# A change to a kernel

A Trainium2 kernel in raw Bass. Each change is traced through the code before it is run; then its result is given, and at the end why.

## The inputs

From the reference program:

~~~python
kernel_name = 'mk_recurrent_d1_jaxref_r2_9564ea'
_drawn_inputs = setup_inputs
def setup_inputs(seed: int=0):
    np.random.seed(seed)
    _w = jnp.asarray
    def _L0_attn_setup():
        import jax, jax.numpy as jnp
        import numpy as np
        D_MODEL = 1024
        N_HEADS = 16
        HEAD_DIM = D_MODEL // N_HEADS
        SCALE = HEAD_DIM ** (-0.5)
        key = jax.random.key(seed)
        ks = jax.random.split(key, 9)
        B, L, D = (4, 2048, D_MODEL)
        s = 1.0 / np.sqrt(D)
        inp = {'x': jax.random.normal(ks[0], (B, L, D), dtype=jnp.float32)}
        inp['Wq'] = jax.random.normal(ks[1], (D, D), dtype=jnp.float32) * s
        inp['bq'] = jnp.zeros((D,), dtype=jnp.float32)
        inp['Wk'] = jax.random.normal(ks[2], (D, D), dtype=jnp.float32) * s
        inp['bk'] = jnp.zeros((D,), dtype=jnp.float32)
        inp['Wv'] = jax.random.normal(ks[3], (D, D), dtype=jnp.float32) * s
        inp['bv'] = jnp.zeros((D,), dtype=jnp.float32)
        inp['Wo'] = jax.random.normal(ks[4], (D, D), dtype=jnp.float32) * s
        inp['bo'] = jnp.zeros((D,), dtype=jnp.float32)
        return inp
    _L0_attn_in = _L0_attn_setup()
    def _L0_ffn_setup():
        import jax, jax.numpy as jnp
        import numpy as np
        E = 8
        K = 2
        CAP = 256
        H = 1024
        F = 4096
        key = jax.random.key(seed)
        ks = jax.random.split(key, 6)
        inp = {'hidden_states': jax.random.normal(ks[0], (2, 512, H), jnp.float32), 'router_w': jax.random.normal(ks[1], (E, H), jnp.float32) * (0.01 / np.sqrt(H)), 'w1': jax.random.normal(ks[2], (F, H), jnp.float32) * (1.0 / np.sqrt(H)), 'b1': jax.random.normal(ks[3], (F,), jnp.float32) * 0.01, 'w2': jax.random.normal(ks[4], (H, F), jnp.float32) * (1.0 / np.sqrt(F)), 'b2': jax.random.normal(ks[5], (H,), jnp.float32) * 0.01}
        return inp
    _L0_ffn_in = _L0_ffn_setup()
    _d = {'L0_attn_x': _L0_attn_in['x'], 'L0_attn_Wq': _L0_attn_in['Wq'], 'L0_attn_bq': _L0_attn_in['bq'], 'L0_attn_Wk': _L0_attn_in['Wk'], 'L0_attn_bk': _L0_attn_in['bk'], 'L0_attn_Wv': _L0_attn_in['Wv'], 'L0_attn_bv': _L0_attn_in['bv'], 'L0_attn_Wo': _L0_attn_in['Wo'], 'L0_attn_bo': _L0_attn_in['bo'], 'L0_ffn_router_w': _L0_ffn_in['router_w'], 'L0_ffn_w1': _L0_ffn_in['w1'], 'L0_ffn_b1': _L0_ffn_in['b1'], 'L0_ffn_w2': _L0_ffn_in['w2'], 'L0_ffn_b2': _L0_ffn_in['b2']}
    _x0 = _d['L0_attn_x']
    _d['L0_attn_x'] = jax.random.normal(jax.random.fold_in(jax.random.key(seed), 1), (4, 1024, 1024), dtype=_x0.dtype)
    del _x0
    return _d
def setup_inputs(seed=0):
    import zlib
    import numpy as np
    out = dict(_drawn_inputs(seed))
    spreads = {'L0_attn_bq': (0.0, 0.432),
     'L0_attn_bk': (0.0, 0.333),
     'L0_attn_bv': (0.0, 0.1),
     'L0_attn_bo': (0.0, 2.0)}
    factors = {'L0_ffn_b1': 8.0, 'L0_ffn_b2': 8.0}
    for name, (base, spread) in spreads.items():
        noise = np.random.default_rng([zlib.crc32(name.encode()), seed]).standard_normal(out[name].shape)
        drawn = base * np.exp(spread * noise) if base else spread * noise
        out[name] = jnp.asarray(drawn.astype(out[name].dtype))
    for name, factor in factors.items():
        out[name] = (out[name] * factor).astype(out[name].dtype)
    return out
~~~

## The kernel

This version passes the check below. Parts that the changes do not touch are left out, as marked.

~~~python
from contextlib import ExitStack
import numpy as np
import concourse.bass as bass
from concourse import mybir
F32 = mybir.dt.float32
F16 = mybir.dt.float16
I32 = mybir.dt.int32
U32 = mybir.dt.uint32
ALU = mybir.AluOpType
ACT = mybir.ActivationFunctionType
AX = mybir.AxisListType
ds = bass.ds
P = 128
TOKENS, D, F = 4096, 1024, 4096
# ... lines 15 to 23 left out
SLOTS = EXPERTS * CAPACITY
SLOT_TILES = SLOTS // P
BLOCK = 512
# ... lines 27 to 29 left out
GF = 512
ATT_GROUPS, FFN_GROUPS = D // GF, F // GF
GROUPS = ATT_GROUPS + FFN_GROUPS
# ... lines 33 to 43 left out
A_OF = {1: "11", 2: "12", 3: "S4", 4: "22", 5: "S1", 6: "S2", 7: "S3"}
B_OF = {1: "11", 2: "21", 3: "22", 4: "T4", 5: "T1", 6: "T2", 7: "T3"}
A_NAMES = ("11", "12", "S2", "S1", "S4", "S3", "22")
# ... lines 47 to 64 left out
def build(nc, x, x_t, w_kv, router, w_up, w_down, b_k, b_v, b_q, b_o, b_1, b_2, out):
# ... lines 66 to 76 left out
    with ExitStack() as ctx:
# ... lines 78 to 84 left out
        def part(at, n):
            at += 16
            return arena[:, at * 1024:at * 1024 + n * 1024]
# ... lines 88 to 127 left out
        UP_AT = {"11": 0, "12": 1, "22": 2, "S1": 0, "S4": 1, "S2": 2, "S3": 3}
# ... lines 129 to 133 left out
        def stored(eng, units):
            for u in range(3):
                last = [i for i in range(units) if i % 3 == u][-1:]
                for i in last:
                    eng.wait_ge(sum_stored[u], 16 * (i // 3 + 1))
        G_STAGE = {"11": 0, "12": 1, "S4": 1, "22": 2, "21": 3, "S3": 3, "S2": 4, "S1": 5}
# ... lines 140 to 150 left out
        def table(at, name_dims, **dims):
            n = int(np.prod(list(dims.values())))
            at += 1024 * CH
            return xnT_f[:, at:at + n].rearrange(name_dims, **dims)
# ... lines 155 to 177 left out
        before = xnT_f[:, 13568:13568 + P // 2].bitcast(F16)
# ... lines 179 to 242 left out
        x_filled = sem("x_filled")
        sums_done, sums_stored = sem("sums_done"), sem("sums_stored")
        xsum_done, xsum_hi, xsum_lo = sem("xsum_done"), sem("xsum_hi"), sem("xsum_lo")
        x11_saved, xraw_saved, xsum_saved = sem("x11_saved"), sem("xraw_saved"), sem("xsum_saved")
        x_loaded = [sem(f"x_loaded{j}") for j in range(7)]
        up_loaded, down_loaded = [sem(f"up_loaded{u}") for u in range(US)], [sem(f"down_loaded{u}") for u in range(DS)]
        up_hi, down_hi = sem("up_hi"), sem("down_hi")
        up_w, down_w = [sem(f"up_w{j}") for j in range(7)], [sem(f"down_w{j}") for j in range(7)]
        up_saved, down_saved = [sem(f"up_saved{j}") for j in range(7)], [sem(f"down_saved{j}") for j in range(7)]
        up_done, copy_ready, quad_sum, hidden = sem("up_done"), sem("copy_ready"), sem("quad_sum"), sem("hidden")
        kvq_loaded = [sem(f"kvq_loaded{f}") for f in range(KQ)]
        phi_ready, ctx_ready = sem("phi_ready"), sem("ctx_ready")
        g_sum, g_hi, g_lo = sem("g_sum"), sem("g_hi"), sem("g_lo")
        down_done, down_added = sem("down_done"), sem("down_added")
        row_loaded, s_stored = sem("row_loaded"), sem("s_stored")
        copied = sem("copied")
        gate_ready, fin_ready = sem("gate_ready"), sem("fin_ready")
        fs_loaded = [sem(f"fs_loaded{i}") for i in range(HALF_TILES)]
        fin_stored = [sem(f"fin_stored{i}") for i in range(PAIRS)]
        block = ctx.enter_context(nc.Block())
        INV_XW = 1.0 / (XS * WS)
        INV_XM = 1.0 / (XS * WM)
        def is_attention(n):
            return n % GROUPS >= FFN_GROUPS
        def attention_quad(k):
            return 4 * (k // (2 * GROUPS)) + k % (2 * GROUPS) - 2 * FFN_GROUPS
        def in_line(k):
            return k % 2 == 1 or k // 2 % GROUPS == 0
        def made(k):
            return ("11", "22", "12", "S2", "S1", "S4", "S3") if in_line(k) else DOWN_A_ORDER
        DOWN_A_ORDER = tuple(DOWN_A)
        def made_count(k, name):
            return 7 * k + made(k).index(name) + 1
        def ended_before(k):
            return k - 1 if k % (2 * GROUPS) and (k % 2 == 0 or k % (2 * GROUPS) == 1) else None
        def f_chunk(k, name):
            w = k // 2 % GROUPS
            w = w if w < FFN_GROUPS else w - FFN_GROUPS
            return 4 * w + 2 * (name[1] == "2") + k % 2
        def slots(k, name):
            at = (k // (2 * GROUPS)) * 2 * BLOCK + (name[0] == "2") * BLOCK
            return slice(at, at + BLOCK)
        def downs_under(n):
            if n % GROUPS == GROUPS - 2:
                return {3: (0,), 4: (1,), 5: (2,), 6: (3,)}
            return {3: (0,), 5: (1,)}
        def downs_in(k):
            if k == 0:
                return 0, (0, 1)
            if k % 2 and k < 2 * GROUPS:
                return (k - 1) // 2, {2 * GROUPS - 1: (4, 5, 6), 2 * GROUPS - 3: ()}.get(k, (2, 3))
            if k == 2 * GROUPS - 2:
# ... lines 295 to 301 stand in the diff
            return 14 * LAST + 14 * (t // 2) + 2 * j + t % 2
        LAST_TILES = (0, 1, 4, 5, 2, 3, 6, 7)
        def chain_bank(k):
            return out_bank(k % 2)
        def other_bank(k):
            return out_bank(1 - k % 2)
        P7_BANK, P4_BANK = out_bank(2), out_bank(3)
        def scores(u):
            return bank[2][0:EXPERTS + 1, u * BLOCK:(u + 1) * BLOCK]
        def by_token(u):
            n = (BLOCK // P) * (EXPERTS + 1)
            return bank[0][:, u * BLOCK:u * BLOCK + n].rearrange("p (t e) -> p t e", e=EXPERTS + 1)
        TRANSPOSED, KEPT = (bank[1], bank[3]), (bank[2], bank[3])
        def all_chunks(pair):
            return pair[:, :].rearrange("p (c t) -> p c t", c=CH)
        WKV_BEHIND = ((), (), (0,), (1, 2), (3, 4), (5, 6, 7, 8), (9, 10, 11), (12, 13, 14, 15))
        def read_selected(copy, u, s, pair, at, signal):
            c = slice(4 * (s % 2), 4 * (s % 2) + 4)
            both = bank[pair][:, :].rearrange("p (c w t) -> p c w t", c=4, w=2)
            copy(xT[u][:, s // 2, c, :], both[:, :, 0, :])
            copy(xnT[:, s // 2, c, at], both[:, :, 1, :]).then_inc(signal, 1)
        @block.sync
        def _(sp):
            sp.dma_start(rw_f[:, :, 0:EXPERTS], router).then_inc(router_loaded, 16)
            def load_xt(b, half):
                if b >= 2:
                    sp.wait_ge(scores_done if half else xt_half, b - 1)
                c = slice(CH // 2 * half, CH // 2 * (half + 1))
                sp.dma_start(xt_in[b % 2][:, c, :], x_t[b][:, c, :]).then_inc((xt_late if half else xt_loaded)[b % 2], 16)
            def load_wkv(q):
                if q >= WL:
                    sp.wait_ge(wkv_ready, q - WL + 1)
                sp.dma_start(kv_stage[q], w_kv[q]).then_inc(wkv_loaded[q % WL], 16)
            sp.dma_start(xt_in[0][:, 0:2, :], x_t[0][:, 0:2, :]).then_inc(xt_first, 16)
            sp.dma_start(xt_in[0][:, 2:4, :], x_t[0][:, 2:4, :]).then_inc(xt_loaded[0], 16)
            load_xt(0, 1)
            load_xt(1, 0)
            load_xt(1, 1)
            for u in range(2):
                sp.dma_start(x_in[u], x_tiles[u]).then_inc(kx_loaded[u], 16)
            load_wkv(0)
            for b, weights in ((2, (1, 2)), (3, (3, 4)), (4, (5, 6)), (5, (7, 8)), (6, (9, 10, 11)), (7, (12, 13, 14, 15))):
                for half in range(2):
                    load_xt(b, half)
                    for q in weights[half::2]:
                        load_wkv(q)
            sp.wait_ge(wkv_ready, SOON + 1)
            sp.dma_start(bk_row, b_k.to_broadcast((P, D))).then_inc(rows_loaded, 16)
            sp.wait_ge(wkv_ready, SOON + 2)
            sp.dma_start(bv_row, b_v.to_broadcast((P, D))).then_inc(v_row_loaded, 16)
            sp.dma_start(bq_c[:, :], b_q).then_inc(biases_loaded, 16)
            sp.dma_start(b1_c[:, :], b_1).then_inc(biases_loaded, 16)
# ... lines 354 to 357 left out
            def tile(t, u):
# ... lines 359 to 361 left out
                at = sp.value_load(start_i[0:1, ds(t, 1)], min_val=0, max_val=SLOTS)
# ... lines 363 to 366 left out
                sp.dma_start(win_dram[:, :, ds(at, P)], window[u]).then_inc(win_stored, 16)
# ... lines 368 to 396 left out
            def save_down(n, products):
                for j in products:
                    sp.wait_ge(down_w[j], 16 * (n + 1))
                    sp.dma_start(down_dram[n, j], down_ring[:, j]).then_inc(down_saved[j], 16)
                    if 7 * n + j + DS < 7 * GROUPS:
                        load_down_op(7 * n + j + DS)
# ... lines 403 to 418 left out
            sp.wait_ge(stage_act, 4 * pairs + 2)
            sp.wait_ge(stage_dve, 6 * pairs + 2)
            for c, at, n in ((0, 0, BLOCK), (4, 0, 2 * BLOCK)):
                for h in (HI, LO):
                    sp.dma_start(xraw_dram[c // 4][:, h, :, 0:n], xnT[:, h, c:c + 4, 2 * BLOCK + at:2 * BLOCK + at + n])\
                      .then_inc(xraw_saved if c else x11_saved, 16)
            sp.wait_ge(sums_done, 1)
            last = 2 * pairs
            at = sp.value_load(start_i[0:1, ds(last, 1)], min_val=0, max_val=SLOTS)
            sp.wait_ge(win_ready, last + 2)
            sp.wait_ge(win_stored, 16 * last + 32)
            apart(sp)
            sp.dma_start(win_dram[:, :, ds(at, P)], window[0]).then_inc(sums_stored, 16)
            load_up_op(US - 1)
            save_up(0, range(7))
            def save_x_sum(i, name):
                sp.wait_ge(xsum_lo, 16)
                sp.dma_start(xop_dram[X_NAMES.index(name)], t_stage[:, i]).then_inc(xsum_saved, 16)
            for d in range(DS):
                load_down_op(d)
            save_up(1, range(5))
            save_x_sum(0, "T1")
            save_down(0, (0,))
            save_up(1, (5,))
            save_down(0, (1,))
            save_up(1, (6,))
            save_x_sum(1, "T3")
            save_up(2, range(5))
            save_x_sum(2, "T4")
            save_down(0, (2,))
            save_up(2, (5,))
            save_down(0, (3,))
            save_up(2, (6,))
            save_x_sum(3, "T2")
            load_row(b_2)
            save_down(0, (4, 5, 6))
            for n in range(GROUPS - 1):
                for j in range(7):
                    save_up(2 * n + 3, (j,))
                    save_down(n + 1, downs_under(n).get(j, ()))
                if n == 0:
                    sp.wait_ge(down_added, 10)
                    load_row(b_o)
                if n == GROUPS - 3:
                    save_up(2 * n + 4, range(7))
                    save_down(n + 1, (2, 3, 4, 5, 6))
                elif n < GROUPS - 2:
                    save_up(2 * n + 4, (0, 1, 2))
                    save_down(n + 1, (2,))
                    save_up(2 * n + 4, (3, 4, 5))
                    save_down(n + 1, (3,))
# ... lines 470 to 476 stand in the diff
                    sp.wait_ge(xsum_saved, 64)
                    sp.wait_ge(x11_saved, 32)
                    sp.wait_ge(xraw_saved, 32)
                name = B_OF[UP[j]]
                c, s = X_AT[name]
                for h in (HI, LO):
                    src = (xop_dram[X_NAMES.index(name), :, h] if name[0] == "T"
                           else xraw_dram[c // 4][:, h, :, s:s + BLOCK])
# ... lines 485 to 490 stand in the diff
            load_row(b_2)
            for j in range(7):
                sp.wait_ge(down_saved[j], 16 * GROUPS)
            load_down(GROUPS)
            n0, k0 = GROUPS, 2 * GROUPS
            load_up(k0 + 1)
            load_up(k0 + 2)
            for n in range(n0, STEPS):
                if n < STEPS - 1:
                    load_up(2 * n + 3)
                    load_down(n + 1)
                    if n == n0:
                        load_row(b_o)
                    if n < STEPS - 2:
                        load_up(2 * n + 4)
                else:
                    sp.wait_ge(up_done, 7 * QUADS)
                    sp.wait_ge(s_stored, 128)
                    load_s(1, range(PAIRS))
            for i in range(HALF_TILES):
                sp.wait_ge(fs_loaded[i], 32)
        @block.gpsimd
        def _(pool):
            ch = Chain(pool, pool_consts)
            nc.gpsimd.memset(ones[:, :], 1.0)
            nc.gpsimd.memset(ones_f, 1.0)
            nc.gpsimd.memset(rw_f[:, :, EXPERTS:EXPERTS + 1], 1.0)
            nc.gpsimd.memset(zero_c[:, :], 0.0)
            nc.gpsimd.memset(nident[:, :], 0.0)
            nc.gpsimd.memset(rstd_t[:, :], 0.0)
            nc.gpsimd.memset(rank[:, TILES:TILES + 2], 0.0)
            nc.gpsimd.memset(rank_kept[:, TILES:TILES + 2], -1.0)
            nc.gpsimd.memset(run_mask[:, :, :], 1.0)
            nc.gpsimd.memset(go_on[:, :], 1.0)
            nc.gpsimd.iota(iota_i, [[1, P]], base=0, channel_multiplier=0)
            nc.gpsimd.iota(meta[:, :, 0], [[P, TILES]], base=0, channel_multiplier=1)
            nc.gpsimd.memset(meta_s[:, :, 0], NO_ROW)
            nc.gpsimd.memset(meta_s[:, :, 1], 0)
            ch.link(nc.gpsimd.memset(ident[:, :], 0.0))
            for t in range(0, TILES + 2, SEQ_TILES):
                nc.gpsimd.memset(go_on[:, t:t + 1], 0.0)
            nc.gpsimd.memset(run_mask[:, :, 0:1], 0.0)
            nc.gpsimd.affine_select(out=before[:, :], in_=ones[:, :], pattern=[[1, P]], compare_op=ALU.is_gt,
                                    fill=0.0, base=0, channel_multiplier=-1)
            ch.link(nc.gpsimd.affine_select(out=ident[:, :], in_=ident[:, :], pattern=[[-1, P]],
                                            compare_op=ALU.not_equal, fill=1.0, base=0,
                                            channel_multiplier=1))
            nc.gpsimd.affine_select(out=nident[:, :], in_=nident[:, :], pattern=[[-1, P]],
                                    compare_op=ALU.not_equal, fill=-1.0, base=0, channel_multiplier=1)
            for u in range(2):
                last = nc.gpsimd.tensor_copy(select[u][:, 0, :], ident[:, :])
            last.then_inc(const_ready, 1)
# ... lines 543 to 597 left out
            for i, n in enumerate((0, 1, 2, 3, 4, 5, 6, 8)):
                if n > FFN_GROUPS - 1:
                    save_s(FFN_GROUPS - 1, FIRST_SUMS + LAST_SUMS)
# ... lines 601 to 625 left out
            save_s(GROUPS + FFN_GROUPS - 1, FIRST_SUMS + LAST_SUMS)
# ... lines 627 to 635 left out
        def _(act):
# ... lines 637 to 669 left out
            with act.Fori(0, tails) as n:
                at = nc.s_assert_within(kept + n * P, 0, SLOTS)
                apart(act)
                act.dma_start(win_dram[:, :, ds(at, P)], zeros).then_inc(tail_stored, 16)
            def zero_columns():
                with act.Fori(0, tails) as n:
                    at = nc.s_assert_within(kept + n * P, 0, SLOTS)
                    for h in (HI, LO):
                        copy(xnT[:, h, 0:4, ds(at, P)], zero_c[:, :].unsqueeze(2).to_broadcast((P, 4, P)))
                copy(act_scratch[:, :], zero_c[:, :]).then_inc(x_filled, 1)
                act.wait_ge(x_filled, 1)
            def tile(t, u, first=False):
# ... lines 682 to 689 left out
                at = act.value_load(start_i[0:1, ds(t + 2, 1)], min_val=0, max_val=SLOTS)
                for s in (0, 2):
                    act.wait_ge(stage_done, 5 * t + 4 + 1 + s + 1)
                    apart(act)
                    read_selected(copy, 1 - u, s, 2 + (u + 1 + s) % 2, ds(at, P), stage_act)
# ... lines 695 to 729 left out
            def high_down(n, j):
                d = 7 * n + j
                act.wait_ge(down_loaded[d % DS], 16 * (d // DS + 1))
                if n:
                    act.wait_ge(down_done, 28 * (n - 1) + 4 * j + 4)
                    act.wait_ge(down_saved[j], 16 * n)
                elif j == 4:
                    stored(act, len(UNITS))
                nc.scalar.activation(down_ring[:, j, :, HI, :], down_stage[d % DS].rearrange("p (c n) -> p c n", c=2),
                                     ACT.Copy, scale=WM).then_inc(down_hi, 1)
# ... lines 740 to 754 left out
            KVQS = [(k, i) for k in range(QUADS) if is_attention(k // 2) for i in range(4)]
# ... lines 756 to 763 left out
            def value(k, i):
                name = VALUES[i]
                if name == "21":
                    act.wait_ge(up_done, 7 * k + UP.index(3) + 1)
                    if k:
                        act.wait_ge(g_lo, made_count(k - 1, "S3"))
# ... lines 770 to 774 left out
                if is_attention(k // 2):
                    a = 4 * attention_quad(k) + i
                    to = ("S2", "S1")[i % 2]
# ... lines 778 to 786 left out
                    if a % KVQ_HALF and ahead // KVQ_HALF == a // KVQ_HALF:
                        load_kvq(ahead)
                else:
                    nc.scalar.activation(g_block(name), src, ACT.Gelu, bias=b1_c[:, col:col + 1], scale=INV_XM)\
                      .then_inc(hidden, 1)
            def high_g(k, name):
                n = k // 2
                if name[0] == "S":
                    act.wait_ge(g_sum, 4 * k + ("S3", "S2", "S4", "S1").index(name) + 1)
                elif is_attention(n):
                    act.wait_ge(ctx_ready, 4 * attention_quad(k) + VALUES.index(name) + 1)
                else:
                    act.wait_ge(hidden, 4 * k + VALUES.index(name) + 1)
                if n:
                    act.wait_ge(down_done, 28 * n if in_line(k) else 28 * (n - 1) + 4 * DOWN_A.index(name) + 4)
                nc.scalar.activation(g_ops[:, A_NAMES.index(name), k % 2, HI, :], g_block(name), ACT.Copy,
                                     scale=CS if is_attention(n) else HS).then_inc(g_hi, 1)
            def gate(half, i):
                act.wait_ge(meta_loaded, 16)
                act.wait_ge(fs_loaded[i], 16 * (half + 1))
                nc.scalar.activation(fs(i, half), fs(i, half), ACT.Silu,
                                     scale=meta_s[:, HALF_TILES * half + i, 1:2].bitcast(F32)).then_inc(gate_ready, 1)
            def gate_weights():
                act.wait_ge(scaled, 1)
                nc.scalar.activation(logits[:, :, :], logits[:, :, :], ACT.Exp)
                nc.scalar.activation(prob[:, :, :], prob[:, :, :], ACT.Exp).then_inc(probs_ready, 1)
            for i in range(16):
                high_x_sum(i)
                if i == 1:
                    gate_weights()
            act.wait_ge(x11_saved, 32)
            for i in range(16, 32):
                if i == 24:
                    act.wait_ge(xraw_saved, 32)
                high_x_sum(i)
                if i >= 20 and i % 2 == 0 and i < 30:
                    high_up(0, (i - 20) // 2)
            act.wait_ge(xsum_done, 32)
            for j in (5, 6):
                high_up(0, j)
            def quad(k):
                half, e = k // (2 * GROUPS), ended_before(k)
                ups = half == 0 and (k == 0 or k % 2 == 1 and k < 2 * GROUPS - 1)
                m, downs = downs_in(k)
                keep_p1(k)
                finishing = k == 2 * GROUPS + 1
                if finishing:
                    for i in range(PAIRS):
                        gate(0, i)
                    keep_p16(k)
                if e is not None:
                    for name in ("S2", "S1", "S4", "S3"):
# ... lines 839 to 845 stand in the diff
                value(k, 0)
                if ups:
                    high_up(k + 1, 1)
                if not before and not finishing:
                    keep_p16(k)
                if ups:
                    high_up(k + 1, 2)
                for j in downs[:-3]:
                    high_down(m, j)
                if in_line(k):
                    high_g(k, "11")
                if ups:
                    high_up(k + 1, 3)
                keep_p165(k)
                for j in downs[-3:-2]:
                    high_down(m, j)
                value(k, 1)
                if ups:
# ... lines 864 to 870 stand in the diff
                    high_up(k + 1, 5)
                if late:
                    value(k, 3)
                if in_line(k):
# ... lines 875 to 881 stand in the diff
                if k == 2 * GROUPS + 2:
                    for i in range(PAIRS, HALF_TILES):
                        gate(0, i)
                if k % (2 * GROUPS) == 2 * FFN_GROUPS - 2:
                    if half == 0:
                        act.wait_ge(sums_stored, 16)
                        act.wait_ge(xsum_done, 24)
                        act.wait_ge(meta_ready, 1)
                    for a in range(KQ):
                        load_kvq(KVQ_HALF * half + a)
            def down(n):
                half = n // GROUPS
                last = n % GROUPS == GROUPS - 1
# ... lines 895 to 907 stand in the diff
                        for i in downs_under(n).get(j, ()):
                            high_down(n + 1, i)
            for half in range(HALVES):
                n0 = half * GROUPS
                quad(2 * n0)
                quad(2 * n0 + 1)
                for n in range(n0, n0 + GROUPS):
                    if n < n0 + GROUPS - 1:
                        quad(2 * n + 2)
                    down(n)
                    if n < n0 + GROUPS - 1:
                        quad(2 * n + 3)
            for i in LAST_TILES:
                gate(1, i)
        @block.vector
        def _(dve):
            scratch = [small[:, 0, n:n + 1] for n in range(TILES)]
            for i, (s, n) in enumerate(((logits_read, 2), (proj_read, 4), (win_stored, 32), (tail_stored, 16),
                         (kv_ready, 2), (stage_dve, 2))):
                nc.vector.memset(scratch[i], 0.0).then_inc(s, n)
            dve.wait_ge(const_ready, 1)
            nc.vector.tensor_copy(iota[:, :], iota_i)
            nc.vector.tensor_copy(ident_f, ident[:, 0:EXPERTS + 1]).then_inc(ident_ready, 1)
            own = Chain(dve, dve_route)
            dve.wait_ge(sums_w_done, 1)
            own.link(nc.vector.tensor_scalar(rw_sum[:, :], bank[3][:, 0:EXPERTS], -1.0 / D, None, ALU.mult))
            def stats_x(u, n, loaded):
                dve.wait_ge(kx_loaded[u], loaded)
                for half in range(2):
                    ins = nc.vector.bn_stats(bn[u][:, half, :], x_in[u][:, half * 512:(half + 1) * 512])
                ins.then_inc(stats_ready, 1)
                dve.wait_ge(stats_ready, n)
                apart(dve)
                nc.vector.bn_aggr(mv[u][:, :], bn[u][:, :, :].rearrange("p a b -> p (a b)")).then_inc(var_ready, 1)
                v, h, a, y = (root[u][:, i:i + 1] for i in range(4))
                dve.wait_ge(var_ready, n)
                apart(dve)
                nc.vector.tensor_scalar(v, mv[u][:, 1:2], EPS, None, ALU.add).then_inc(root_step, 1)
                dve.wait_ge(root_step, 8 * n - 7)
                apart(dve)
                nc.vector.tensor_scalar(h, v, -0.5, None, ALU.mult).then_inc(root_step, 1)
                nc.vector.tensor_scalar(y.bitcast(I32), v.bitcast(I32), -0.5, 1597463007.0, ALU.mult, ALU.add)\
                  .then_inc(root_step, 1)
                for i in range(3):
                    dve.wait_ge(root_step, 8 * n - 5 + 2 * i)
                    apart(dve)
                    nc.vector.scalar_tensor_tensor(a, y, h, y, ALU.mult, ALU.mult).then_inc(root_step, 1)
                    dve.wait_ge(root_step, 8 * n - 4 + 2 * i)
                    apart(dve)
                    last = i == 2
                    nc.vector.scalar_tensor_tensor(rstd[u][:, :] if last else y, a, 1.5, y, ALU.add, ALU.mult)\
                      .then_inc(rstd_ready if last else root_step, 1)
# ... lines 960 to 1070 left out
            def zero_columns():
# ... lines 1072 to 1074 left out
                with dve.Fori(0, tails) as n:
                    at = nc.s_assert_within(kept + n * P, 0, SLOTS)
                    for h in (HI, LO):
                        nc.vector.tensor_copy(xnT[:, h, 4:8, ds(at, P)],
# ... lines 1079 to 1094 left out
            def tile(t, u, g, first=False):
# ... lines 1096 to 1100 left out
                def read_odd(s):
                    dve.wait_ge(stage_done, 5 * t + 4 + 1 + s + 1)
                    read_selected(nc.vector.tensor_copy, 1 - u, s, 2 + (u + 1 + s) % 2, ds(at, P), stage_dve)
                read_k(0)
                sums(u, t, 5 * t + 4)
                at = dve.value_load(start_i[0:1, ds(t + 2, 1)], min_val=0, max_val=SLOTS)
# ... lines 1107 to 1158 left out
            last = 2 * pairs
            sums(0, last, 10 * pairs + 4)
# ... lines 1161 to 1172 left out
            def low_down(n, j):
                d = 7 * n + j
                dve.wait_ge(down_hi, d + 1)
                nc.vector.scalar_tensor_tensor(down_ring[:, j, :, LO, :], down_stage[d % DS].rearrange("p (c n) -> p c n", c=2),
                                               WM, down_ring[:, j, :, HI, :], ALU.mult, ALU.subtract).then_inc(down_w[j], 16)
# ... lines 1178 to 1202 left out
            def p167(k):
                dve.wait_ge(up_done, 7 * k + UP.index(7) + 1)
                dve.wait_ge(copy_ready, 3 * k + 2)
                if k:
                    dve.wait_ge(g_lo, made_count(k - 1, "S4"))
# ... lines 1208 to 1215 left out
            def phi(k, i):
                v = g_block(VALUES[i])
                dve.wait_ge(hidden, 4 * k + i + 1)
                nc.vector.scalar_tensor_tensor(v, g_block(("S2", "S1")[i % 2]), 1.0, v, ALU.min, ALU.add).then_inc(phi_ready, 1)
# ... lines 1220 to 1226 left out
            def context(k, i):
                if is_attention(k // 2):
                    phi(k, i)
                    times_sums(k, i)
            def value_ready(k, name):
                i = VALUES.index(name) + 1
                if is_attention(k // 2):
# ... lines 1234 to 1236 left out
            def s3(k):
                value_ready(k, "21")
                nc.vector.tensor_tensor(g_block("S3"), g_block("11"), g_block("21"), ALU.subtract).then_inc(g_sum, 1)
            def s2(k):
                dve.wait_ge(g_sum, 4 * k + 1)
                nc.vector.tensor_tensor(g_block("S2"), g_block("22"), g_block("S3"), ALU.subtract).then_inc(g_sum, 1)
            def s4(k):
                dve.wait_ge(g_sum, 4 * k + 2)
                dve.wait_ge(g_lo, made_count(k, "12"))
                nc.vector.tensor_tensor(g_block("S4"), g_block("12"), g_block("S2"), ALU.subtract).then_inc(g_sum, 1)
            def s1(k):
                nc.vector.tensor_tensor(g_block("S1"), g_block("S2"), g_block("11"), ALU.add).then_inc(g_sum, 1)
            def low_g(k, name):
                dve.wait_ge(g_hi, made_count(k, name))
                to = g_ops[:, A_NAMES.index(name), k % 2, :, :]
                nc.vector.scalar_tensor_tensor(to[:, LO, :], g_block(name), CS if is_attention(k // 2) else HS,
                                               to[:, HI, :], ALU.mult, ALU.subtract).then_inc(g_lo, 1)
            def add_down(n, j, h):
                dve.wait_ge(down_done, 28 * n + 4 * j + 2 * h + 2)
                half, w, c = n // GROUPS, n % GROUPS, DOWN_INTO[j]
                to = acc[:, 2 * h:2 * h + 2, c, :]
                src = bank[2 + h][:, :].rearrange("p (t e) -> p t e", t=2)
                if w in (0, FFN_GROUPS) and j in (0, 2, 3, 4):
                    if w:
                        dve.wait_ge(s_stored, 64 * half + 64)
                    elif half == 0:
                        dve.wait_ge(xsum_saved, 64)
                    else:
                        dve.wait_ge(fin_ready, PAIRS if c < 2 else HALF_TILES)
                    dve.wait_ge(row_loaded, 32 * half + (32 if w else 16))
                    scale = 1.0 / ((CS if w else HS) * WM)
                    bias = b_row[:, (c % 2) * BLOCK:(c % 2 + 1) * BLOCK].unsqueeze(1).to_broadcast((P, 2, BLOCK))
                    ins = nc.vector.scalar_tensor_tensor(to, src, scale, bias, ALU.mult, ALU.add)
                else:
                    dve.wait_ge(down_added, 14 * n + 2 * j + h - 1)
                    scale = 1.0 / ((CS if is_attention(n) else HS) * WM)
                    ins = nc.vector.scalar_tensor_tensor(to, src, scale, to, ALU.mult, ALU.add)
                ins.then_inc(down_added, 1)
            def last_add(j, t):
                dve.wait_ge(down_done, 14 * LAST + last_at(j, t) + 1)
                dve.wait_ge(down_added, last_at(j, t) - 1 if j else 14 * LAST)
                to = acc[:, t, DOWN_INTO[j], :]
                nc.vector.scalar_tensor_tensor(to, bank[2 + t // 2][:, (t % 2) * BLOCK:(t % 2 + 1) * BLOCK], 1.0 / (CS * WM),
                                               to, ALU.mult, ALU.add).then_inc(down_added, 1)
            def result(half, i):
                if half:
                    dve.wait_ge(gate_ready, HALF_TILES + LAST_TILES.index(i) + 1)
                    dve.wait_ge(down_added, last_at(6 if i >= PAIRS else 4, i % PAIRS) + 1)
                else:
                    dve.wait_ge(gate_ready, i + 1)
                    dve.wait_ge(down_added, 14 * (GROUPS - 1) + (14 if i >= PAIRS else 10))
                row = acc[:, i % PAIRS, 2 * (i // PAIRS):2 * (i // PAIRS) + 2, :].rearrange("p c e -> p (c e)")
                nc.vector.tensor_tensor(fs(i, half), fs(i, half), row, ALU.mult).then_inc(fin_ready, 1)
            def quad(k):
# ... lines 1291 to 1297 stand in the diff
                    s4(e)
                    s1(e)
                    low_g(e, "S2")
                    low_g(e, "S1")
                c11(k)
                if e is not None:
                    low_g(e, "S4")
                    low_g(e, "S3")
                if ups:
                    low_up(k + 1, 0)
                context(k, 0)
                if ups:
                    low_up(k + 1, 1)
                p167(k)
                finishing = k == 2 * GROUPS + 1
                if finishing:
                    result(0, 0)
                if ups:
                    low_up(k + 1, 2)
                for j in downs[:-3]:
                    low_down(m, j)
                if in_line(k):
                    low_g(k, "11")
                if ups:
                    low_up(k + 1, 3)
                c22(k)
                if finishing:
                    result(0, 1)
                for j in downs[-3:-2]:
                    low_down(m, j)
                context(k, 1)
                if ups:
                    low_up(k + 1, 4)
                c21(k)
                if finishing:
# ... lines 1333 to 1339 stand in the diff
                    low_up(k + 1, 5)
                if not last:
                    context(k, 3)
                if finishing:
# ... lines 1344 to 1350 stand in the diff
            def down(n):
                half = n // GROUPS
                last = n % GROUPS == GROUPS - 1
                k = 2 * n + 2
                ups = half == 0 and not last
                for j in range(7):
                    add_down(n, j, 0)
                    low = {3: (0, 1), 4: (2, 3), 5: (4,), 6: (5,)}.get(j, ()) if n == GROUPS else (j - 1,) if j else ()
                    for i in () if last else low:
                        low_g(k, DOWN_A[i])
                        if i == 0:
                            s4(k)
                            s1(k)
                    add_down(n, j, 1)
# ... lines 1365 to 1372 stand in the diff
                    if ups:
                        low_up(2 * n + 3, j)
                        for i in downs_under(n).get(j, ()):
                            low_down(n + 1, i)
                if not last:
                    low_g(k, DOWN_A[6])
            def last_down(n):
                half, e = n // GROUPS, 2 * n + 1
                phi(e, 3)
                for at in range(14):
                    if half:
                        j, h = at % 7, at // 7
# ... lines 1385 to 1390 stand in the diff
                        if at == 0:
# ... lines 1392 to 1408 stand in the diff
            for half in range(HALVES):
                n0 = half * GROUPS
                quad(2 * n0)
                quad(2 * n0 + 1)
                for n in range(n0, n0 + GROUPS):
                    if n < n0 + GROUPS - 1:
                        quad(2 * n + 2)
                        down(n)
                        quad(2 * n + 3)
                    else:
                        last_down(n)
        @block.tensor
        def _(pe):
            mm = nc.tensor.matmul
            pe.wait_ge(const_ready, 1)
            pe.wait_ge(router_loaded, 16)
            for c in range(CH):
                ins = mm(bank[3][:, 0:EXPERTS], ones_f, rw_f[:, c, 0:EXPERTS], start=(c == 0), stop=(c == CH - 1))
            ins.then_inc(sums_w_done, 1)
            pe.wait_ge(ident_ready, 1)
            def scores_by_expert(u, chunks):
                for c in chunks:
                    ins = mm(scores(u), rw_f[:, c, :], xt_in[u][:, c, :], start=(c == 0), stop=(c == CH - 1))
                return ins
            def second_half(u, loaded, chunks):
                pe.wait_ge(xt_late[u], 16 * loaded)
                return scores_by_expert(u, chunks)
            def scores_by_token(u, b):
                pe.wait_ge(scores_read, b + 1)
                pe.wait_ge(logits_read, b + 1)
                for i in range(BLOCK // P):
                    ins = mm(by_token(u)[:, i, :],
                             by_expert[u][0:EXPERTS + 1, i * P:(i + 1) * P], ident_f[0:EXPERTS + 1, :],
                             start=True, stop=True)
                ins.then_inc(logits_done, 1)
            def block_scores(u, b, loaded):
                pe.wait_ge(xt_loaded[u], 16 * loaded)
                scores_by_expert(u, range(CH // 4))
                scores_by_token(1 - u, b - 1)
                scores_by_expert(u, range(CH // 4, CH // 2)).then_inc(xt_half, 1)
            pe.wait_ge(xt_first, 16)
            scores_by_expert(0, range(CH // 4))
            pe.wait_ge(xt_loaded[0], 16)
            scores_by_expert(0, range(CH // 4, CH // 2)).then_inc(xt_half, 1)
            second_half(0, 1, range(CH // 2, CH)).then_inc(scores_done, 1)
            with pe.Fori(0, TOKEN_BLOCKS // 2 - 1) as g:
                for u in (1, 0):
                    block_scores(u, 2 * g + 2 - u, g + 2 - u)
                    second_half(u, g + 2 - u, range(CH // 2, CH)).then_inc(scores_done, 1)
            block_scores(1, TOKEN_BLOCKS - 1, TOKEN_BLOCKS // 2)
            second_half(1, TOKEN_BLOCKS // 2, range(CH // 2, CH - 2))
# ... lines 1460 to 1569 left out
            def x_sum_product(i):
# ... lines 1571 to 1575 left out
                for m, (name, plus) in enumerate(terms):
                    cc, at = (0 if name[0] == "1" else 4) + c, 2 * BLOCK * half + (BLOCK if name[1] == "2" else 0)
                    for h in (HI, LO):
                        ins = mm(out_bank(2 * c + b), (ident if plus else nident)[:, :], xnT[:, h, cc, at:at + BLOCK],
# ... lines 1580 to 1641 left out
            def down(n):
                ends = n % GROUPS == GROUPS - 1
                if ends:
                    first_chunks(n)
                for j in range(7):
                    pe.wait_ge(down_w[j], 16 * (n + 1))
                    pe.wait_ge(g_lo, made_count(2 * n + 1, DOWN_A[j]))
                    for t in range(PAIRS):
# ... lines 1650 to 1652 left out
                        down_tile(n, j, t, (1,) if ends and j == 0 else (0, 1))
# ... lines 1654 to 1709 left out
~~~

## The check

Each version is built for the chip and then run in the instruction-level simulator with its race detector on. The run must end, and the outputs must be finite and agree with the reference within bounds. A version can fail by a data race, a semaphore race, a deadlock, NaN or inf, wrong values, a read of memory that it has not written, or a refusal by the build. The simulator fills memory that was never written with NaN and refuses most reads of bytes that still belong to an earlier tile. The race detector takes semaphore waits and drains, with what follows from them, as order. Queue order serves between TensorE's matmuls and transposes, except in the row-tile case below; on another engine it does not order a compute instruction's write after an earlier compute instruction's read, whatever the distance. It also counts as data races, when nothing orders them, two engines on one PSUM bank and 32-partition quadrant, reads included; two matmuls from different row tiles of one tiling mode into one bank and quadrant; and two Pool instructions in which different Q7 cores both read or both write the same 16 partitions, the cores being counted from each operand's start partition. A wait on an engine's compute instruction covers its earlier compute instructions. Most reads of SBUF or PSUM bytes last written under another tensor's name are refused, padding included.

## Change 1, to the kernel above

~~~diff
--- before.py
+++ after.py
@@ -295,7 +295,7 @@
                 return k // 2 - 1, (2, 3, 4, 5, 6)
             return k // 2 - 1, (4, 5, 6) if 0 < k < 2 * GROUPS else ()
         def behind_adds(k):
-            return is_attention(k // 2) and k < 2 * GROUPS
+            return {2 * FFN_GROUPS: (6,), 2 * GROUPS - 2: (5, 6), 2 * GROUPS - 1: (5, 6)}.get(k, ())
         VALUES = ("11", "22", "12", "21")
         LAST = STEPS - 1
         def last_at(j, t):
@@ -470,7 +470,7 @@
                     save_up(2 * n + 4, (6,))
                     save_down(n + 1, (4, 5, 6))
                 else:
-                    save_down(n + 1, (4, 5, 6))
+                    save_down(n + 1, (4,))
             for j in range(7):
                 sp.wait_ge(up_done, 7 * (2 * GROUPS - 1) + j + 1)
                 if j == 0:
@@ -485,6 +485,7 @@
                     sp.dma_start(x_op(name)[:, h], src).then_inc(x_loaded[j], 16)
                 sp.wait_ge(up_saved[j], 16 * 2 * GROUPS)
                 sp.dma_start(up_ring(j), up_dram[0, j]).then_inc(up_w[j], 16)
+            save_down(GROUPS - 1, (5, 6))
             sp.wait_ge(s_stored, 64)
             load_s(0, range(PAIRS))
             sp.wait_ge(down_added, 14 * (GROUPS - 1))
@@ -839,7 +840,7 @@
                         high_g(e, name)
                 if ups:
                     high_up(k + 1, 0)
-                late, ends = is_attention(k // 2), k == 2 * GROUPS - 1
+                late = is_attention(k // 2)
                 before = late or k and is_attention((k - 1) // 2)
                 if before:
                     keep_p16(k)
@@ -864,7 +865,7 @@
                     high_up(k + 1, 4)
                 if in_line(k):
                     high_g(k, "22")
-                for j in () if ends else downs[-2:-1]:
+                for j in set(downs[-2:-1]) - set(behind_adds(k)):
                     high_down(m, j)
                 value(k, 2)
                 if ups:
@@ -875,7 +876,7 @@
                     high_g(k, "12")
                 if not late:
                     value(k, 3)
-                for j in downs[-2:] if ends else () if behind_adds(k) else downs[-1:]:
+                for j in set(downs[-1:]) - set(behind_adds(k)):
                     high_down(m, j)
                 if ups:
                     high_up(k + 1, 6)
@@ -895,13 +896,15 @@
                 k = 2 * n + 2
                 ups = half == 0 and not last
                 if last:
+                    for i in behind_adds(2 * n + 1):
+                        high_down(n, i)
                     high_g(2 * n + 1, "S2")
                     for name in ("S1", "S4", "S3"):
                         high_g(2 * n + 1, name)
-                if half == 0 and not last and behind_adds(k):
-                    high_down(n, 6)
                 for j in range(7):
                     if not last:
+                        for i in behind_adds(2 * n)[j:j + 1]:
+                            high_down(n, i)
                         high_g(k, DOWN_A[j])
                     if ups:
                         high_up(2 * n + 3, j)
@@ -1291,7 +1294,7 @@
                 half, e = k // (2 * GROUPS), ended_before(k)
                 ups = half == 0 and (k == 0 or k % 2 == 1 and k < 2 * GROUPS - 1)
                 m, downs = downs_in(k)
-                ends, last = k == 2 * GROUPS - 1, k % (2 * GROUPS) == 2 * GROUPS - 1
+                last = k % (2 * GROUPS) == 2 * GROUPS - 1
                 if e is not None:
                     s3(e)
                     s2(e)
@@ -1333,7 +1336,7 @@
                     result(0, 2)
                 if in_line(k):
                     low_g(k, "22")
-                for j in () if ends else downs[-2:-1]:
+                for j in set(downs[-2:-1]) - set(behind_adds(k)):
                     low_down(m, j)
                 context(k, 2)
                 if ups:
@@ -1344,7 +1347,7 @@
                     result(0, 3)
                 if in_line(k):
                     low_g(k, "12")
-                for j in () if ends or behind_adds(k) else downs[-1:]:
+                for j in set(downs[-1:]) - set(behind_adds(k)):
                     low_down(m, j)
                 if ups:
                     low_up(k + 1, 6)
@@ -1365,8 +1368,8 @@
                     if n == GROUPS and j < 2:
                         for i in range(PAIRS + 2 * j, PAIRS + 2 * j + 2):
                             result(0, i)
-                    if j == 0 and half == 0 and behind_adds(k):
-                        low_down(n, 6)
+                    for i in behind_adds(2 * n)[j:j + 1]:
+                        low_down(n, i)
                     if j == (2 if n == GROUPS else 0) and not last:
                         s3(k)
                         s2(k)
@@ -1385,6 +1388,8 @@
                         last_add(j, 2 * h)
                         if at == 0:
                             times_sums(e, 3)
+                        if at == 1:
+                            low_g(e, "S2")
                         last_add(j, 2 * h + 1)
                     else:
                         j, h = at // 2, at % 2
@@ -1392,17 +1397,20 @@
                             times_sums(e, 3)
                             s3(e)
                         add_down(n, j, h)
-                        for i in {5: (5,), 7: (6,)}.get(at, ()):
+                        for i in behind_adds(e)[at - 4:at - 3] if at >= 4 else ():
                             low_down(n, i)
                     if at == 0:
                         if half:
                             s3(e)
                         s2(e)
-                        low_g(e, "S2")
+                    elif at == 1:
+                        if not half:
+                            low_g(e, "S2")
                         s4(e)
                         s1(e)
+                        low_g(e, "S1")
                     elif at < 4:
-                        low_g(e, ("S1", "S4", "S3")[at - 1])
+                        low_g(e, ("S4", "S3")[at - 2])
                     if half:
                         for i in {5: (0,), 6: (1,), 7: (4,), 8: (5,), 11: (2,), 12: (3,), 13: (6, 7)}.get(at, ()):
                             result(half, i)
~~~

### Trace

1. Hunks in order.
 - `behind_adds(k)` changes from a boolean to a table of products.
 - SP: `save_down(n + 1, (4, 5, 6))` shrinks to `(4,)`, and `save_down(GROUPS - 1, (5, 6))` is added after the reload loop. Semaphores: `down_w`, `down_saved`.
 - ACT `quad`: `ends` goes. The last two entries of `downs` are filtered by `behind_adds(k)` (`down_stage`, `down_ring`, `down_hi`).
 - ACT `down`: the last step of half 0 gets `behind_adds(2 * n + 1)`. Other steps get `behind_adds(2 * n)[j:j + 1]` instead of product 6 under `behind_adds(k)`.
 - DVE `quad`: the same filtering.
 - DVE `down`: `behind_adds(2 * n)[j:j + 1]` after each second add.
 - DVE `last_down`: `low_g` and `low_down` are moved (`g_ops`, `g_lo`).

2. Constants. `D // GF` = 2, `F // GF` = 8, so GROUPS = 10. The table is {16: (6,), 18: (5, 6), 19: (5, 6)}. The old predicate was true for k = 16..19.

3. Which products does each quad own? `downs_in` gives:
 - k=0 -> (0, (0, 1))
 - k=1 -> (0, (2, 3))
 - k=2 -> (0, (4, 5, 6))
 - k=15 -> (7, (2, 3))
 - k=16 -> (7, (4, 5, 6))
 - k=17 -> (8, ())
 - k=18 -> (8, (2, 3, 4, 5, 6))
 - k=19 -> (9, (4, 5, 6))
 - k>=20 -> ().

4. First trips. For k=2, `set((6,)) - set(())` is {6}, so `high_down(0, 6)` and `low_down(0, 6)` still run in the quad. For k=1, the two filtered slices give 2 and 3. Every slice holds at most one element, so set order cannot matter. Quads up to 15 are unchanged, and `behind_adds(2 * n)` is empty for n = 0..7. `ends` has no further printed use in either quad.

5. Middle trip, k=16, ACT. m=7. `downs[-3:-2]` gives `high_down(7, 4)`, and `downs[-2:-1]` minus {6} gives `high_down(7, 5)`. `downs[-1:]` minus {6} is empty, so product (7, 6) is left for later. The loop order is `quad(2 * n + 2)` and then `down(n)`, so quad 16 is followed by `down(7)`.

6. Does `down(7)` take up (7, 6)? The new line is `for i in behind_adds(2 * n)[j:j + 1]` with n=7. `behind_adds(14)` is (), so all seven slices are empty. The removed line used k = 2n+2 = 16 and issued `high_down(n, 6)` there. The index has moved by one group. The other calls in `down(7)` are `downs_under(7)` = {3: (0,), 5: (1,)}, and they work on n+1 = 8.

7. Does a later call make it? `down(8)` evaluates `behind_adds(16)` = (6,), but calls `high_down(8, 6)`. No printed call produces (7, 6) on ACT.

8. DVE for the same product. `quad(16)` filters 6 out. `down(7)` runs `behind_adds(14)`, which is empty, so `low_down(7, 6)` is absent too. The only printed increment of `down_w[j]` in the first half is `.then_inc(down_w[j], 16)` in `low_down`. After n = 0..6, `down_w[6]` stands at 7 * 16 = 112.

9. Who waits for it? PE `down(7)` at j=6 has `pe.wait_ge(down_w[j], 16 * (n + 1))`, which is 128. SP `save_down(7, (4, 5, 6))`, issued in its n=6 trip, has the same wait at 128. The one later increment that could lift 112 is `low_down(8, 6)`, after `low_down` waits for `down_hi`. ACT's `high_down(8, 6)` first needs `down_done` >= 28 * 7 + 4 * 6 + 4 = 224 and `down_saved[6]` >= 128. Both follow the blocked PE and SP instructions, so the ring is closed. The reloads of the second half lie later on SP, behind its blocked wait.

10. Does the stop come even earlier? ACT must pass `high_g(16, DOWN_A[6])` before leaving `down(7)`. `in_line(16)` is false, so its wait is `down_done` >= 28 * 7 + 28 = 224, which again needs PE's j=6 product. On DVE, `low_down(8, 0)` waits `down_hi` >= 57, while the skipped increment leaves 56 after `high_down(8, 0)`. `high_down(8, 1)` at j=5 would lift it. Whether PE gets that far while DVE stands depends on bank waits in omitted lines. Either branch ends in a stop.

11. Could this surface as a race first? `down_hi` is incremented by ACT alone, in FIFO order, so the wait at 57 has one possible fulfiller. `high_down(8, 0)` still waits on `down_loaded`, `down_done` >= 200 and `down_saved[0]` >= 128 before it overwrites `down_ring[0]`. The count slip makes DVE wait for a later increment, never an earlier one, so no access runs ahead.

12. k=18 repeats the fault. Quad 18 withholds (8, 5) and (8, 6), and `down(8)` asks for `behind_adds(16)` = (6,). Product (8, 5) would be lost as well.

13. The k=19 part. Quad 19 issues (9, 4). ACT `down(9)` uses `behind_adds(19)` = (5, 6). DVE slices at-4 give 5 at at=4 and 6 at at=5. These pair up, and SP's delayed `save_down(9, (5, 6))` names the same two. This ending is consistent but is never reached.

14. `last_down`: in half 0, `low_g` takes S2 and S1 at at=1, S4 at at=2 and S3 at at=3. In half 1, S2 is issued between the two `last_add` calls of at=1, then S1, S4 and S3 follow. The order S2, S1, S4, S3 of `made` is kept. The operands are the same tiles on the same engine, so no new legality question arises for the build.

15. Weighing. The missing product (7, 6) is certain on every schedule and is met in the eighth group, before any reworked ending. PE and SP wait for 128 on a semaphore that stays at 112, and ACT and DVE wait behind them. The forecast is a deadlock.

Verdict before the run: it deadlocks (chance of passing: 3 in 100).

### Result

The version deadlocked.

~~~text
DeadlockException: Deadlock detected!
simulate(): machine quiescent with 40 timeline(s) still parked — deadlock:
  core 0 I-1318: parked on SemWait { wait: SyncWait { sync_type: semaphore, id: 210, ant_name: Some("down_w6"), wait_mode: sem_ge_imm, wait_value: Some(128), wait_reg: None }, receive_overhead_ns: 0 }
  core 0 I-14276: parked on SemWait { wait: SyncWait { sync_type: semaphore, id: 238, ant_name: Some("down_added"), wait_mode: sem_ge_imm, wait_value: Some(107), wait_reg: None }, receive_overhead_ns: 29 }
~~~

## Trying a fix

Steps 6 to 10 found this: `behind_adds(2 * n)` drops product (7, 6). Parked `down_w6` at 128 fits SP's `save_down(7, (4, 5, 6))`; `down_added` at 107 is likely PE at j=5. Both `down` loops need quad `k`'s entry, also for step 12's (8, 5).

~~~diff
--- before.py
+++ after.py
@@ -904,5 +904,5 @@
                 for j in range(7):
                     if not last:
-                        for i in behind_adds(2 * n)[j:j + 1]:
+                        for i in behind_adds(k)[j:j + 1]:
                             high_down(n, i)
                         high_g(k, DOWN_A[j])
@@ -1369,5 +1369,5 @@
                         for i in range(PAIRS + 2 * j, PAIRS + 2 * j + 2):
                             result(0, i)
-                    for i in behind_adds(2 * n)[j:j + 1]:
+                    for i in behind_adds(k)[j:j + 1]:
                         low_down(n, i)
                     if j == (2 if n == GROUPS else 0) and not last:
~~~

With `k = 2 * n + 2`, `down(7)` makes (7, 6) and `down(8)` makes (8, 5) and (8, 6), in the same order on ACT and DVE, so `down_hi` counts match products again. Later steps get an empty tuple. The remaining risk is the untested ending: S2 between two `last_add` calls would deadlock if `DOWN_A[1]` were S2, and SP's late save rests on left-out waits. The counts that can be recounted close, so a pass is likely. Chance of passing: 85 in 100.

The patched version passed the check.

The pass confirms that the withheld products are now made up and that the reworked ending runs to its end, S2 between two `last_add` calls included. It does not prove either hunk alone, and the patched version was not run on a chip. The patch cures the fault, adds no wait beyond those inside `high_down` and `low_down`, and gives up no part of the change. The late-save risk named in the try did not show in this run, and the waits that it rested on are left out.

## Why change 1 failed

The rule that decides is that every product withheld from a quad needs exactly one later maker on ScalarE and one on VectorE. It comes from the kernel's own counts. Before the change, `down(n)` looked up `behind_adds(k)`, the same index as the quad just run. A chip would hang too (not run): the waits are unsatisfiable, which the Trainium skill's page on debugging hangs lists as a usual cause.

The trace in hindsight. The forecast of a deadlock was right, and step 6 decided it: the withheld product sits under 16, and the lookup used 14. Step 15 has "PE and SP wait for 128". That is likely true of SP only: VectorE stops after 98 + 8 = 106 adds, so TensorE is likely held by a bank wait at j = 5, before its j = 6 wait. The same holds for "the blocked PE and SP instructions" in step 9, though its order of the instructions is right. Step 10 had the 57 against 56 right but left open how far TensorE gets, since that rests on left-out lines. Step 12's second loss is mended by the same lookup, as `behind_adds(18)` is (5, 6). Step 13's ending stands unchanged in the patched version, which passed.

To carry over. When work is moved out of one unrolled step by a table keyed on a step index, evaluate the table at both the place that withholds and the place that makes up, and check that each product is issued exactly once.
